# A change to a kernel

A Trainium2 kernel in Tile for eight cores. Each change is traced through the code before it is run; then its result is given, and at the end why.

## The kernel

This version passes the check below.

~~~python
import concourse.bass as bass
import concourse.tile as tile
from concourse import mybir
from concourse.masks import make_identity
BF = mybir.dt.bfloat16
F32 = mybir.dt.float32
U32 = mybir.dt.uint32
ALU = mybir.AluOpType
AF = mybir.ActivationFunctionType
D = 192
I = 384
NS = 16
R = 48
T = 64
TOK = 128
HID = 512
E = 8
EPS = 1e-5
def input_shard_spec():
    return {"x": (("core_a", "core_b", "hbm"), None, None, None)}
def _windows(src2d, rows):
    return [src2d[0:rows, 0:128], src2d[0:rows, 64:192]]
def kernel(tc, ins, outs):
    nc = tc.nc
    x = ins["x"]
    proj_w, proj_b, pos = ins["L0_tok_proj_w"], ins["L0_tok_proj_b"], ins["L0_tok_pos_emb"]
    in_proj_w, conv_w, conv_b = ins["L0_attn_in_proj_w"], ins["L0_attn_conv_w"], ins["L0_attn_conv_b"]
    x_proj_w, dt_proj_w, dt_proj_b = ins["L0_attn_x_proj_w"], ins["L0_attn_dt_proj_w"], ins["L0_attn_dt_proj_b"]
    A_log, Dp, out_proj_w = ins["L0_attn_A_log"], ins["L0_attn_D"], ins["L0_attn_out_proj_w"]
    alpha, fg = ins["L0_attn_alpha"], ins["L0_attn_feature_gating"]
    gate_w = ins["L0_ffn_gate_w"]
    w1, w2, w3 = ins["L0_ffn_w1"], ins["L0_ffn_w2"], ins["L0_ffn_w3"]
    ws1, ws2, ws3 = ins["L0_ffn_ws1"], ins["L0_ffn_ws2"], ins["L0_ffn_ws3"]
    out = outs[0]
    with (
        tc.sbuf_pool(name="const", bufs=1) as cp,
        tc.sbuf_pool(name="work", bufs=1) as wp,
        tc.sbuf_pool(name="rot", bufs=3) as rp,
        tc.psum_pool(name="psA", bufs=6) as pq,
        tc.psum_pool(name="psB", bufs=2) as pgen,
        tc.manual_schedule(),
    ):
        def q(name, shape=(128, 512), dt=F32):
            return pq.tile(list(shape), dt, name=name, tag="q")
        def gen(name, shape, dt=F32):
            return pgen.tile(list(shape), dt, name=name, tag="gen")
        ident = cp.tile([128, 128], BF, name="ident")
        make_identity(nc, ident[:])
        def warm(n, t=None):
            t = q("warm") if t is None else t
            for _ in range(n):
                nc.tensor.matmul(t[:, 0:128], lhsT=ident[:], rhs=ident[:], start=True, stop=True)
        xs = wp.tile([64, 8, 8, 16], BF, name="xs")
        nc.sync.dma_start(out=xs[:].rearrange("r p w q -> r (p w q)"), in_=x[:, :, :, :].rearrange("b c h w -> (b c h w)").rearrange("(r f) -> r f", f=1024))
        nc.scalar.preload_act_table_set("natural_log_exp_and_others")
        cw_s = cp.tile([128, 3, 4], BF, name="cw_s")
        nc.scalar.dma_start(out=cw_s[:], in_=conv_w[:, 0, :].rearrange("(c p) k -> p c k", p=128))
        alog_s = cp.tile([128, 3, NS], BF, name="alog_s")
        nc.scalar.dma_start(out=alog_s[:], in_=A_log.rearrange("(c p) k -> p c k", p=128))
        posb = cp.tile([65, D], BF, name="posb")
        nc.gpsimd.dma_start(out=posb[0:64, :], in_=pos[0])
        nc.gpsimd.dma_start(out=posb[64:65, :], in_=proj_b[None, :])
        dtw_s = cp.tile([128, 3, R], BF, name="dtw_s")
        nc.gpsimd.dma_start(out=dtw_s[:], in_=dt_proj_w.rearrange("(c p) k -> p c k", p=128))
        xpn = cp.tile([R, I], BF, name="xpn")
        nc.gpsimd.dma_start(out=xpn[:], in_=x_proj_w[0:R, :])
        cb_s = cp.tile([128, 3], BF, name="cb_s")
        nc.gpsimd.dma_start(out=cb_s[:], in_=conv_b.rearrange("(c p) -> p c", p=128))
        gw_s = cp.tile([E, D], BF, name="gw_s")
        projT = cp.tile([128, 4, D], BF, name="projT")
        nc.sync.dma_start_transpose(out=projT[:], in_=proj_w[:, :])
        inT = cp.tile([128, 2, 2 * I], BF, name="inT")
        for j, win in enumerate(_windows(in_proj_w, 2 * I)):
            nc.sync.dma_start_transpose(out=inT[:, j:j + 1, :], in_=win)
        xpT = cp.tile([128, 3, R + 2 * NS], BF, name="xpT")
        nc.sync.dma_start_transpose(out=xpT[:], in_=x_proj_w[:, :])
        def chan(eng, src, name):
            t = cp.tile([128, 3], BF, name=name)
            eng.dma_start(out=t[:], in_=src.rearrange("(c p) -> p c", p=128))
            return t
        dtb_s = chan(nc.gpsimd, dt_proj_b[:], "dtb_s")
        al_s = chan(nc.sync, alpha[:], "al_s")
        d_s = chan(nc.sync, Dp[:], "d_s")
        fg_s = chan(nc.sync, fg[:], "fg_s")
        nc.sync.dma_start(out=gw_s[:], in_=gate_w[:, :])
        def load_pair(a_t, srcs):
            for j in range(2):
                nc.sync.dma_start_transpose(out=a_t[:, j:j + 1, :], in_=srcs[j])
        sT1 = cp.tile([128, 2, HID], BF, name="sT1")
        load_pair(sT1, _windows(ws1, HID))
        sT3 = cp.tile([128, 2, HID], BF, name="sT3")
        load_pair(sT3, _windows(ws3, HID))
        w1T, w3T, w2T = [], [], []
        w1f = w1.rearrange("e h d -> (e h) d")
        w3f = w3.rearrange("e h d -> (e h) d")
        w2f = w2.rearrange("e d h -> (e d) h")
        e0 = 0
        for g, G in enumerate((4, 2, 2)):
            t1 = cp.tile([128, 2, G * HID], BF, name=f"t1_{g}")
            t3 = cp.tile([128, 2, G * HID], BF, name=f"t3_{g}")
            t2 = cp.tile([128, 4, G * D], BF, name=f"t2_{g}")
            load_pair(t1, _windows(w1f[e0 * HID:(e0 + G) * HID], G * HID))
            load_pair(t3, _windows(w3f[e0 * HID:(e0 + G) * HID], G * HID))
            if g == 0:
                sT2 = cp.tile([128, 4, D], BF, name="sT2")
                nc.sync.dma_start_transpose(out=sT2[:], in_=ws2[:, :])
                outT = cp.tile([128, 3, D], BF, name="outT")
                nc.sync.dma_start_transpose(out=outT[:], in_=out_proj_w[:, :])
            nc.sync.dma_start_transpose(out=t2[:], in_=w2f[e0 * D:(e0 + G) * D])
            for i in range(G):
                w1T.append(t1[:, :, i * HID:(i + 1) * HID])
                w3T.append(t3[:, :, i * HID:(i + 1) * HID])
                w2T.append(t2[:, :, i * D:(i + 1) * D])
            e0 += G
        w1T.append(sT1[:]); w3T.append(sT3[:]); w2T.append(sT2[:])
        def diag(out, vals, m):
            nc.gpsimd.affine_select(out=out, in_=vals.unsqueeze(2).to_broadcast([128, m, 128]), compare_op=ALU.is_equal, fill=0.0, base=0,
                                    pattern=[[0, m], [-1, 128]], channel_multiplier=1)
        eps_t = cp.tile([128, 1], F32, name="eps_t")
        nc.vector.memset(eps_t[:], EPS)
        one_t = cp.tile([128, 1], F32, name="one_t")
        nc.vector.memset(one_t[:], 1.0)
        euler = cp.tile([128, E], F32, name="euler")
        nc.vector.memset(euler[:], 2.718281828459045)
        ones = cp.tile([128, 128], BF, name="ones")
        nc.vector.memset(ones[:], 1.0)
        sel = cp.tile([65, 128], BF, name="sel")
        nc.vector.memset(sel[:], 1.0)
        hidpad = wp.tile([128, 3, 2, T + 3], BF, name="hidpad")
        nc.vector.memset(hidpad[:, :, :, 0:3], 0.0)
        c_s = wp.tile([128, 128], BF, name="c_s")
        nc.vector.memset(c_s[:], 0.0)
        xTs = []
        for nm in "12":
            t = wp.tile([128, 2, 128], BF, name="xT" + nm)
            nc.vector.memset(t[0:64, 1, :], 0.0)
            xTs.append(t)
        dA_t = []
        for i in range(4):
            t = wp.tile([128, 8, T], F32, name=f"dA{i}")
            nc.vector.memset(t[:, :, 0:1], 0.0)
            dA_t.append(t)
        for b in range(2):
            nc.vector.tensor_copy(out=sel[0:64, :].rearrange("p (r b m) -> p r b m", r=2, b=2)[:, :, b, :], in_=ident[0:64, 0:64].rearrange("p (m r) -> p r m", r=2))
        pid = cp.tile([64, 2, 32], BF, name="pid")
        nc.vector.tensor_copy(out=pid[:], in_=ident[0:64, 0:64].rearrange("p (g h) -> p h g", h=2))
        csel = cp.tile([128, NS, 128], BF, name="csel")
        nc.vector.tensor_copy(out=csel[:], in_=ident[:, 64:64 + NS].unsqueeze(2).to_broadcast([128, NS, 128]))
        warm(20)
        PTps = [q(f"PTp{r}", [128, 2, 4, 32]) for r in range(2)]
        xr = wp.tile([64, 8, 8, 16], BF, name="xr")
        for a in range(2):
            nc.vector.tensor_copy(out=xr[:, 4 * a:4 * a + 4].rearrange("r w p q -> r p w q"), in_=xs[:, :, 4 * a:4 * a + 4, :])
            for r in range(2):
                for j in range(2):
                    nc.tensor.matmul(PTps[r][:, a, 2 * j:2 * j + 2, :], lhsT=xr[:, 4 * a + 2 * r + j].rearrange("r p q -> r (p q)"), rhs=pid[:], start=True, stop=True)
        PT = wp.tile([128, 4, 128], BF, name="PT")
        for r in range(2):
            (nc.vector.tensor_copy, nc.scalar.copy)[r](out=PT[:, :, r * 64:(r + 1) * 64].rearrange("f k (g a) -> f k g a", a=2), in_=PTps[r][:].rearrange("f a k g -> f k g a"))
        mps = [q("mp", [128, I]) for _ in range(3)]
        dwp = gen("dwp", [R, 3, 128], BF)
        h0p = gen("h0p", [128, D])
        def embed(p, stop):
            nc.tensor.matmul(p[:], lhsT=sel[:], rhs=posb[:], start=True, stop=False)
            for k in range(4):
                nc.tensor.matmul(p[:], lhsT=PT[:, k, :], rhs=projT[:, k, :], start=False, stop=(stop and k == 3))
        warm(4, h0p)
        embed(h0p, True)
        Aex = cp.tile([128, 2, NS], BF, name="Aex")
        nc.scalar.activation(out=Aex[:], in_=alog_s[:, 0:2, :], func=AF.Exp)
        Aex2 = cp.tile([128, NS], F32, name="Aex2")
        nc.scalar.activation(out=Aex2[:], in_=alog_s[:, 2, :], func=AF.Exp)
        warm(2, mps[0])
        for c in range(3):
            nc.tensor.transpose(dwp[:, c, :], dtw_s[:, c, :], ident[:])
        warm(9, mps[0])
        dwT = cp.tile([R, I], BF, name="dwT")
        Cwd = cp.tile([128, 12, 128], BF, name="Cwd")
        diag(Cwd[:], cw_s[:].rearrange("p c k -> p (c k)"), 12)
        Cbd = cp.tile([128, 3, 128], BF, name="Cbd")
        diag(Cbd[:], cb_s[:], 3)
        Adiag = cp.tile([128, 3, NS, 128], BF, name="Adiag")
        for c in range(2):
            diag(Adiag[:, c], Aex[:, c, :], NS)
        Mdt = cp.tile([128, 3, I], BF, name="Mdt")
        iota_i = cp.tile([128, E], mybir.dt.int32, name="iota_i")
        nc.gpsimd.iota(iota_i[:], pattern=[[1, E]], base=0, channel_multiplier=0)
        iota_f = cp.tile([128, E], F32, name="iota_f")
        nc.gpsimd.tensor_copy(out=iota_f[:], in_=iota_i[:])
        def layernorm(src, dst, nm, between=lambda: None):
            st = wp.tile([128, 6], F32, name="st" + nm)
            nc.vector.bn_stats(out=st[:], in_=src)
            hc = wp.tile([128, D], F32, name="h" + nm)
            nc.scalar.copy(out=hc[:], in_=src)
            mv = wp.tile([128, 2], F32, name="mv" + nm)
            nc.vector.bn_aggr(out=mv[:], in_=st[:])
            between()
            lv = wp.tile([128, 1], F32, name="lv" + nm)
            nc.scalar.activation(out=lv[:], in_=mv[:, 1:2], func=AF.Ln, bias=eps_t[:])
            rs = wp.tile([128, 1], F32, name="rs" + nm)
            nc.scalar.activation(out=rs[:], in_=lv[:], func=AF.Exp, scale=-0.5)
            nc.scalar.preload_act_table_set("silu_and_others")
            nc.vector.tensor_scalar(out=dst, in0=hc[:], scalar1=mv[:, 0:1], scalar2=rs[:], op0=ALU.subtract, op1=ALU.mult)
            return hc
        def transpose_x(xn, i):
            p = [(gen if i + j == 0 else q)(f"xTp{i}{j}", [128, 128], BF) for j in range(2)]
            nc.tensor.transpose(p[0][:], xn[:, 0:128], ident[:])
            nc.tensor.transpose(p[1][:], xn[:, 64:192], ident[:])
            s = xTs[i]
            nc.vector.tensor_copy(out=s[:, 0, :], in_=p[0][:])
            nc.vector.tensor_copy(out=s[64:128, 1, :], in_=p[1][64:128, :])
            return s
        xn = wp.tile([128, D], BF, name="xn")
        layernorm(h0p[:], xn[:], "1", lambda: nc.vector.tensor_copy(out=dwT[:], in_=dwp[:].rearrange("r c i -> r (c i)")))
        for c in range(3):
            nc.tensor.matmul(mps[c][:], lhsT=xpn[:, c * 128:(c + 1) * 128], rhs=dwT[:], start=True, stop=True)
            nc.scalar.copy(out=Mdt[:, c, :], in_=mps[c][:])
        xT = transpose_x(xn, 0)
        for c in range(3):
            hp = (gen if c == 2 else q)("hidp", [128, 128])
            for j in range(2):
                nc.tensor.matmul(hp[:], lhsT=inT[:, j, c * 128:(c + 1) * 128], rhs=xT[:, j, :], start=(j == 0), stop=(j == 1))
            nc.vector.tensor_copy(out=hidpad[:, c, :, 3:3 + T].rearrange("p b (m r) -> p r b m", r=2), in_=hp[:].rearrange("p (r b m) -> p r b m", r=2, b=2))
        gatep = gen("gatep", [128, 3, 128])
        for c in range(3):
            cc = 3 + c
            for j in range(2):
                nc.tensor.matmul(gatep[:, c, :], lhsT=inT[:, j, cc * 128:(cc + 1) * 128], rhs=xT[:, j, :], start=(j == 0), stop=(j == 1))
        sg = wp.tile([128, 3, 2, 2, T // 2], BF, name="sg")
        nc.scalar.activation(out=sg[:].rearrange("p c r b m -> p c (r b m)"), in_=gatep[:], func=AF.Silu)
        hB = wp.tile([128, 3, 128], BF, name="hB")
        for c in range(3):
            cvp = q("convp", [128, 2, T])
            for k in range(4):
                nc.tensor.matmul(cvp[:], lhsT=Cwd[:, c * 4 + k, :], rhs=hidpad[:, c, :, k:k + T], start=(k == 0), stop=False)
            nc.tensor.matmul(cvp[:], lhsT=Cbd[:, c, :], rhs=ones[:].rearrange("p (b t) -> p b t", b=2), start=False, stop=True)
            nc.scalar.activation(out=hB[:, c, :], in_=cvp[:].rearrange("p b t -> p (b t)"), func=AF.Silu)
        nc.scalar.preload_act_table_set("natural_log_exp_and_others")
        dtb_f = cp.tile([128, 3], F32, name="dtb_f")
        nc.vector.tensor_copy(out=dtb_f[:], in_=dtb_s[:])
        for n in range(NS):
            nc.vector.tensor_scalar(out=Adiag[:, 2, n, :], in0=ident[:], scalar1=Aex2[:, n:n + 1], scalar2=None, op0=ALU.mult)
        dt = wp.tile([128, 3, 2, T], BF, name="dt")
        u = wp.tile([128, 3, 128], BF, name="u")
        vm = wp.tile([128, 3, 128], F32, name="vm")
        ev = wp.tile([128, 3, 128], F32, name="ev")
        b_s = wp.tile([128, NS], F32, name="b_s")
        dtps = []
        for c in range(3):
            dp = q("dtp", [128, 128])
            for k in range(3):
                nc.tensor.matmul(dp[:], lhsT=Mdt[:, k, c * 128:(c + 1) * 128], rhs=hB[:, k, :], start=(k == 0), stop=(k == 2))
            dtps.append(dp)
            if c == 0:
                bp = gen("bp", [128, NS])
                for k in range(3):
                    nc.tensor.matmul(bp[:], lhsT=hB[:, k, :], rhs=xpT[:, k, R:R + NS], start=(k == 0), stop=(k == 2))
        cpp = gen("cpp", [R + 2 * NS, 128])
        for k in range(3):
            nc.tensor.matmul(cpp[:], lhsT=xpT[:, k, :], rhs=hB[:, k, :], start=(k == 0), stop=(k == 2))
        def sp_in(c):
            nc.vector.tensor_scalar(out=vm[:, c, :], in0=dtps[c][:], scalar1=dtb_f[:, c:c + 1], scalar2=20.0, op0=ALU.add, op1=ALU.min)
        def sp_act(cs):
            nc.scalar.activation(out=ev[:, cs, :], in_=vm[:, cs, :], func=AF.Exp)
            nc.scalar.activation(out=ev[:, cs, :], in_=ev[:, cs, :], func=AF.Ln, bias=one_t[:])
        def sp_dt(c):
            nc.vector.scalar_tensor_tensor(out=dt[:, c].rearrange("p b t -> p (b t)"), in0=dtps[c][:], scalar=dtb_f[:, c:c + 1], in1=ev[:, c, :], op0=ALU.add, op1=ALU.max)
        def sp_al(c):
            nc.vector.tensor_tensor(out=dt[:, c, :, T - 1], in0=dt[:, c, :, T - 1], in1=al_s[:, c:c + 1].to_broadcast([128, 2]), op=ALU.mult)
        def sp_u(c):
            nc.vector.tensor_tensor(out=u[:, c, :], in0=dt[:, c].rearrange("p b t -> p (b t)"), in1=hB[:, c, :], op=ALU.mult)
        uT = wp.tile([128, 3, 128], BF, name="uT")
        ups = {}
        def u_tr(c):
            ups[c] = q("up", [128, 128], BF)
            nc.tensor.transpose(ups[c][:], u[:, c, :], ident[:])
        def u_ev(c):
            (nc.vector.tensor_copy if c == 0 else nc.scalar.copy)(out=uT[:, c, :], in_=ups[c][:])
        Bd = wp.tile([128, NS, 128], BF, name="Bd")
        Dd = cp.tile([128, 3, 128], BF, name="Dd")
        Cb = wp.tile([128, NS, 128], BF, name="Cb")
        sgC = wp.tile([128, 4, 2, 64], BF, name="sgC")
        def emit_C(k):
            t = q("Cp", [128, 4, 128])
            for n in range(4):
                nc.tensor.matmul(t[:, n, :], lhsT=csel[:, k * 4 + n, :], rhs=c_s[:], start=True, stop=True)
            (nc.vector.tensor_copy if k == 3 else nc.scalar.copy)(out=Cb[:, k * 4:(k + 1) * 4, :], in_=t[:])
        yB = wp.tile([128, 3, 128], BF, name="yB")
        units = [(c, h) for c in range(3) for h in range(4)]
        dbs, prs, yps = {}, {}, {}
        def zmm(i):
            c, h = units[i]
            zt = q("zt")
            for n in range(4):
                nc.tensor.matmul(zt[:, n * 128:(n + 1) * 128], lhsT=Adiag[:, c, h * 4 + n, :],
                                 rhs=dt[:, c].rearrange("p b t -> p (b t)"), start=True, stop=True)
            dA = dA_t[i % 4]
            nc.scalar.activation(out=dA[:, :, 1:T], in_=zt[:].rearrange("p (m t) -> p m t", t=T)[:, :, 1:T], func=AF.Exp, scale=-1.0)
        def dbmm(i):
            c, h = units[i]
            db = q("db")
            nc.tensor.matmul(db[:], lhsT=uT[:, c, :], rhs=Bd[:, h * 4:h * 4 + 4, :].rearrange("p n t -> p (n t)"), start=True, stop=True)
            dbs[i] = db
        def scan(i, ns=slice(0, 4)):
            if i not in prs:
                prs[i] = (rp.tile([128, 4, 128], BF, name="S"), rp.tile([128, 4, 128], BF, name="pr"))
            S = prs[i][0][:, ns, :]
            nc.vector.tensor_tensor_scan(out=S.rearrange("p n t -> p (n t)"), data0=dA_t[i % 4][:].rearrange("p (n b) t -> p n b t", b=2)[:, ns].rearrange("p n b t -> p (n b t)"),
                                         data1=dbs[i][:].rearrange("p (n t) -> p n t", n=4)[:, ns, :].rearrange("p n t -> p (n t)"), initial=0.0, op0=ALU.mult, op1=ALU.add)
        def prod(i, ns=slice(0, 4), eng=nc.gpsimd):
            S, pr = prs[i]
            h = units[i][1]
            if i < 11:
                eng.tensor_tensor(out=pr[:, ns, :], in0=S[:, ns, :], in1=Cb[:, h * 4:h * 4 + 4, :][:, ns, :], op=ALU.mult)
            else:
                eng.tensor_tensor(out=pr[:, ns, :].rearrange("p n (r g) -> p n r g", r=2), in0=S[:, ns, :].rearrange("p n (g r) -> p n r g", r=2), in1=sgC[:, ns], op=ALU.mult)
        def ysum(i):
            c, h = units[i]
            if h == 0:
                yps[c] = gen("yp", [128, 128])
                nc.tensor.matmul(yps[c][:], lhsT=Dd[:, c, :], rhs=hB[:, c, :], start=True, stop=False)
            for n in range(4):
                nc.tensor.matmul(yps[c][:], lhsT=ident[:], rhs=prs[i][1][:, n, :], start=False, stop=(i in (3, 7, 10) and n == 3))
        def ygate(c):
            nc.vector.tensor_tensor(out=yB[:, c, :].rearrange("p (r b m) -> p r b m", r=2, b=2), in0=yps[c][:].rearrange("p (b m r) -> p r b m", b=2, r=2), in1=sg[:, c], op=ALU.mult)
        for c in range(3):
            sp_in(c)
            if c == 0:
                nc.vector.tensor_copy(out=b_s[:], in_=bp[:])
        nc.vector.tensor_copy(out=c_s[64:80, :], in_=cpp[64:80, :])
        warm(9)
        emit_C(3)
        warm(8)
        diag(Bd[:, 0:4], b_s[:, 0:4], 4)
        diag(Bd[:, 4:16], b_s[:, 4:16], 12)
        diag(Dd[:], d_s[:], 3)
        nc.gpsimd.tensor_tensor(out=sg[:, :, 1, :, T // 2 - 1], in0=sg[:, :, 1, :, T // 2 - 1], in1=fg_s[:].unsqueeze(2).to_broadcast([128, 3, 2]), op=ALU.mult)
        nc.gpsimd.tensor_tensor(out=sgC[:], in0=Cb[:, 12:16, :].rearrange("p n (g r) -> p n r g", r=2), in1=sg[:, 2].rearrange("p r b m -> p r (b m)").unsqueeze(1).to_broadcast([128, 4, 2, 64]), op=ALU.mult)
        sp_act(slice(0, 1))
        sp_act(slice(1, 3))
        sp_dt(0)
        sp_al(0)
        sp_u(0)
        zmm(0)
        u_tr(0)
        sp_dt(1)
        u_ev(0)
        dbmm(0)
        sp_al(1)
        sp_dt(2)
        sp_u(1)
        sp_al(2)
        sp_u(2)
        zmm(1)
        emit_C(0)
        scan(0)
        prod(0)
        dbmm(1)
        emit_C(1)
        scan(1)
        prod(1)
        zmm(2); dbmm(2)
        u_tr(1)
        u_tr(2)
        u_ev(1)
        u_ev(2)
        emit_C(2)
        zmm(3); dbmm(3)
        scan(2)
        prod(2)
        gwT = cp.tile([128, 2, E], BF, name="gwT")
        for i in range(3, 12):
            if i + 1 < 12:
                zmm(i + 1); dbmm(i + 1)
            ysum(i - 3)
            if i < 11:
                scan(i)
                prod(i, slice(0, 3 if i == 10 else 4))
            if i == 6:
                gwp = q("gwp", [128, 2, E], BF)
                nc.tensor.transpose(gwp[:, 0, :], gw_s[:, 0:128], ident[0:E, 0:E])
                nc.tensor.transpose(gwp[:, 1, :], gw_s[:, 64:192], ident[0:E, 0:E])
                nc.scalar.copy(out=gwT[:], in_=gwp[:])
            if i == 7:
                ygate(0)
            if i == 10:
                ygate(1)
        scan(11, slice(0, 2))
        prod(10, slice(3, 4), nc.vector)
        scan(11, slice(2, 4))
        for ns in (slice(0, 2), slice(2, 4)):
            prod(11, ns, nc.vector)
        ysum(9)
        op_ = gen("op_", [128, D])
        embed(op_, False)
        for c in range(2):
            nc.tensor.matmul(op_[:], lhsT=yB[:, c, :], rhs=outT[:, c, :], start=False, stop=False)
        warm(10)
        ysum(10)
        ygate(2)
        for n in range(4):
            nc.tensor.matmul(op_[:], lhsT=prs[11][1][:, n, :], rhs=outT[:, 2, :], start=False, stop=False)
        nc.tensor.matmul(op_[:], lhsT=yB[:, 2, :], rhs=outT[:, 2, :], start=False, stop=True)
        warm(18)
        xn2 = wp.tile([128, D], BF, name="xn2")
        h2 = layernorm(op_[:], xn2[:], "2")
        x2T = transpose_x(xn2, 1)
        lgp = gen("lgp", [128, E])
        for j in range(2):
            nc.tensor.matmul(lgp[:], lhsT=x2T[:, j, :], rhs=gwT[:, j, :], start=(j == 0), stop=(j == 1))
        lg = wp.tile([128, E], F32, name="lg")
        nc.vector.tensor_copy(out=lg[:], in_=lgp[:])
        m8 = wp.tile([128, 8], F32, name="m8")
        nc.vector.max(out=m8[:], in_=lg[:])
        ms = wp.tile([128, 8], F32, name="ms")
        nc.vector.tensor_scalar(out=ms[:], in0=m8[:], scalar1=m8[:, 0:1], scalar2=None, op0=ALU.subtract)
        e8 = wp.tile([128, 8], F32, name="e8")
        nc.gpsimd.tensor_tensor(out=e8[:], in0=euler[:], in1=ms[:], op=ALU.pow)
        ix = wp.tile([128, 8], U32, name="ix")
        nc.vector.max_index(out=ix[:], in_max=m8[:], in_values=lg[:])
        ixf = wp.tile([128, 2], F32, name="ixf")
        nc.vector.tensor_copy(out=ixf[:], in_=ix[:, 0:2])
        cwt = wp.tile([128, E], F32, name="cwt")
        zs = wp.tile([128, 1], F32, name="zs")
        s2 = wp.tile([128, 1], F32, name="s2")
        den = wp.tile([128, 1], F32, name="den")
        rec = wp.tile([128, 1], F32, name="rec")
        wt = wp.tile([128, 2], F32, name="wt")
        q0 = wp.tile([128, E], F32, name="q0")
        q1 = wp.tile([128, E], F32, name="q1")
        def gate1():
            nc.vector.reduce_sum(out=zs[:], in_=e8[:], axis=mybir.AxisListType.X)
            nc.vector.tensor_tensor(out=s2[:], in0=e8[:, 0:1], in1=e8[:, 1:2], op=ALU.add)
            nc.vector.scalar_tensor_tensor(out=den[:], in0=zs[:], scalar=1e-20, in1=s2[:], op0=ALU.mult, op1=ALU.add)
        def gate2():
            nc.vector.reciprocal(out=rec[:], in_=den[:])
        def gate3():
            nc.vector.tensor_scalar(out=wt[:], in0=e8[:, 0:2], scalar1=rec[:], scalar2=None, op0=ALU.mult)
            nc.vector.tensor_scalar(out=q0[:], in0=iota_f[:], scalar1=ixf[:, 0:1], scalar2=wt[:, 0:1], op0=ALU.is_equal, op1=ALU.mult)
            nc.vector.tensor_scalar(out=q1[:], in0=iota_f[:], scalar1=ixf[:, 1:2], scalar2=wt[:, 1:2], op0=ALU.is_equal, op1=ALU.mult)
            nc.vector.tensor_tensor(out=cwt[:], in0=q0[:], in1=q1[:], op=ALU.add)
        acc = wp.tile([128, D], F32, name="acc")
        mine = wp.tile([128, D], BF, name="mine")
        order = [8] + list(range(8))
        abs_, yp2s = {}, {}
        def up_mm(e, halves=(0,)):
            nh = 2 if e == 7 else 1
            w = HID // nh
            if halves[0] == 0:
                abs_[e] = []
            for k in halves:
                ab = [q(f"ab{a}") for a in range(2)]
                for a, wT in ((0, w1T[e]), (1, w3T[e])):
                    for m in range(w // 128):
                        ms_ = slice(k * w + m * 128, k * w + (m + 1) * 128)
                        for j in range(2):
                            nc.tensor.matmul(ab[a][:, m * 128:(m + 1) * 128], lhsT=wT[:, j, ms_], rhs=x2T[:, j, :], start=(j == 0), stop=(j == 1))
                abs_[e].append(ab)
        def act(e):
            hh = rp.tile([128, HID], BF, name="hh")
            sl = rp.tile([128, HID], BF, name="sl")
            w = HID // len(abs_[e])
            for k, ab in enumerate(abs_[e]):
                qs = slice(k * w, (k + 1) * w)
                nc.scalar.activation(out=sl[:, qs], in_=ab[0][:, 0:w], func=AF.Silu)
                nc.vector.tensor_tensor(out=hh[:, qs], in0=ab[1][:, 0:w], in1=sl[:, qs], op=ALU.mult)
            abs_[e] = hh
        def down_mm(e):
            hh = abs_[e]
            yp2 = q("yp3", [128, D]) if e == 7 else gen("yp2", [128, D])
            for m in range(4):
                nc.tensor.matmul(yp2[:], lhsT=hh[:, m * 128:(m + 1) * 128], rhs=w2T[e][:, m, :], start=(m == 0), stop=(m == 3))
            yp2s[e] = yp2
        def accum(e):
            if e == 8:
                nc.vector.tensor_tensor(out=acc[:], in0=yp2s[e][:], in1=h2[:], op=ALU.add)
                return
            dst = mine if e == 7 else acc
            nc.vector.scalar_tensor_tensor(out=dst[:], in0=yp2s[e][:], scalar=cwt[:, e:e + 1], in1=acc[:], op0=ALU.mult, op1=ALU.add)
        up_mm(8)
        act(8)
        up_mm(0)
        up_mm(1)
        down_mm(8)
        act(0)
        gate1()
        up_mm(2)
        down_mm(0)
        accum(8)
        gate2()
        act(1)
        gate3()
        accum(0)
        for e in range(1, 5):
            up_mm(e + 2)
            down_mm(e)
            act(e + 1)
            accum(e)
        up_mm(7, (0,))
        down_mm(5)
        up_mm(7, (1,))
        act(6)
        accum(5)
        act(7)
        down_mm(6)
        accum(6)
        down_mm(7)
        accum(7)
        every = wp.tile([64, 8, 2, D], BF, name="every")
        with tc.collective(replica_groups=[list(range(8))], shared_outs=[every[:]], sems=1) as cc:
            (recv,) = cc.sems
            inc = 0
            for r in range(2):
                inc += cc.remote_dma_broadcast_einops(every[:, :, r, :], mine[r * 64:(r + 1) * 64, :], remote_sem=recv, repeat="R p f -> S p R f")
            cc.wait_inc(recv, inc, acquire=[every[:]])
        of = out.rearrange("b (m r) d -> (b m) (r d)", r=2).rearrange("(k p) f -> p k f", p=64)
        nc.sync.dma_start(out=of, in_=every[:].rearrange("p k r d -> p k (r d)"))
~~~

## The check

Each version is built for the chip and then run in the instruction-level simulator with its race detector on. The run must end, and the outputs must be finite and agree with the reference within bounds. A version can fail by a data race, a semaphore race, a deadlock, NaN or inf, wrong values, a read of memory that it has not written, or a refusal by the build. The simulator fills memory that was never written with NaN and refuses most reads of bytes that still belong to an earlier tile. Tile gives a tile its slot at its first write; tiles of one tag take their slots in the order in which the code first writes them, while other ready work may be reordered; a deadlock over slots is found when the kernel is built. The race detector takes semaphore waits and drains, with what follows from them, as order. Queue order serves between TensorE's matmuls and transposes, except in the row-tile case below; on another engine it does not order a compute instruction's write after an earlier compute instruction's read, whatever the distance. It also counts as data races, when nothing orders them, two engines on one PSUM bank and 32-partition quadrant, reads included; two matmuls from different row tiles of one tiling mode into one bank and quadrant; and two Pool instructions in which different Q7 cores both read or both write the same 16 partitions, the cores being counted from each operand's start partition. A wait on an engine's compute instruction covers its earlier compute instructions. Most reads of SBUF or PSUM bytes last written under another tensor's name are refused, padding included.

## Change 1, to the kernel above

~~~diff
--- before.py
+++ after.py
@@ -64,21 +64,20 @@
         nc.gpsimd.dma_start(out=dtw_s[:], in_=dt_proj_w.rearrange("(c p) k -> p c k", p=128))
         xpn = cp.tile([R, I], BF, name="xpn")
         nc.gpsimd.dma_start(out=xpn[:], in_=x_proj_w[0:R, :])
-        cb_s = cp.tile([128, 3], BF, name="cb_s")
-        nc.gpsimd.dma_start(out=cb_s[:], in_=conv_b.rearrange("(c p) -> p c", p=128))
         gw_s = cp.tile([E, D], BF, name="gw_s")
         projT = cp.tile([128, 4, D], BF, name="projT")
         nc.sync.dma_start_transpose(out=projT[:], in_=proj_w[:, :])
         inT = cp.tile([128, 2, 2 * I], BF, name="inT")
         for j, win in enumerate(_windows(in_proj_w, 2 * I)):
             nc.sync.dma_start_transpose(out=inT[:, j:j + 1, :], in_=win)
-        xpT = cp.tile([128, 3, R + 2 * NS], BF, name="xpT")
-        nc.sync.dma_start_transpose(out=xpT[:], in_=x_proj_w[:, :])
         def chan(eng, src, name):
             t = cp.tile([128, 3], BF, name=name)
             eng.dma_start(out=t[:], in_=src.rearrange("(c p) -> p c", p=128))
             return t
-        dtb_s = chan(nc.gpsimd, dt_proj_b[:], "dtb_s")
+        cb_s = chan(nc.sync, conv_b[:], "cb_s")
+        dtb_s = chan(nc.sync, dt_proj_b[:], "dtb_s")
+        xpT = cp.tile([128, 3, R + 2 * NS], BF, name="xpT")
+        nc.sync.dma_start_transpose(out=xpT[:], in_=x_proj_w[:, :])
         al_s = chan(nc.sync, alpha[:], "al_s")
         d_s = chan(nc.sync, Dp[:], "d_s")
         fg_s = chan(nc.sync, fg[:], "fg_s")
@@ -166,10 +165,10 @@
                 nc.tensor.matmul(p[:], lhsT=PT[:, k, :], rhs=projT[:, k, :], start=False, stop=(stop and k == 3))
         warm(4, h0p)
         embed(h0p, True)
-        Aex = cp.tile([128, 2, NS], BF, name="Aex")
-        nc.scalar.activation(out=Aex[:], in_=alog_s[:, 0:2, :], func=AF.Exp)
-        Aex2 = cp.tile([128, NS], F32, name="Aex2")
-        nc.scalar.activation(out=Aex2[:], in_=alog_s[:, 2, :], func=AF.Exp)
+        Aex = cp.tile([128, 3, NS], BF, name="Aex")
+        nc.scalar.activation(out=Aex[:], in_=alog_s[:], func=AF.Exp)
+        Aex2 = cp.tile([128, NS // 2], F32, name="Aex2")
+        nc.scalar.activation(out=Aex2[:], in_=alog_s[:, 2, 0:NS // 2], func=AF.Exp)
         warm(2, mps[0])
         for c in range(3):
             nc.tensor.transpose(dwp[:, c, :], dtw_s[:, c, :], ident[:])
@@ -177,11 +176,12 @@
         dwT = cp.tile([R, I], BF, name="dwT")
         Cwd = cp.tile([128, 12, 128], BF, name="Cwd")
         diag(Cwd[:], cw_s[:].rearrange("p c k -> p (c k)"), 12)
+        Adiag = cp.tile([128, 3, NS, 128], BF, name="Adiag")
+        diag(Adiag[:, 0], Aex[:, 0, :], NS)
         Cbd = cp.tile([128, 3, 128], BF, name="Cbd")
         diag(Cbd[:], cb_s[:], 3)
-        Adiag = cp.tile([128, 3, NS, 128], BF, name="Adiag")
-        for c in range(2):
-            diag(Adiag[:, c], Aex[:, c, :], NS)
+        diag(Adiag[:, 1], Aex[:, 1, :], NS)
+        diag(Adiag[:, 2, NS // 2:], Aex[:, 2, NS // 2:], NS // 2)
         Mdt = cp.tile([128, 3, I], BF, name="Mdt")
         iota_i = cp.tile([128, E], mybir.dt.int32, name="iota_i")
         nc.gpsimd.iota(iota_i[:], pattern=[[1, E]], base=0, channel_multiplier=0)
@@ -238,7 +238,7 @@
         nc.scalar.preload_act_table_set("natural_log_exp_and_others")
         dtb_f = cp.tile([128, 3], F32, name="dtb_f")
         nc.vector.tensor_copy(out=dtb_f[:], in_=dtb_s[:])
-        for n in range(NS):
+        for n in range(NS // 2):
             nc.vector.tensor_scalar(out=Adiag[:, 2, n, :], in0=ident[:], scalar1=Aex2[:, n:n + 1], scalar2=None, op0=ALU.mult)
         dt = wp.tile([128, 3, 2, T], BF, name="dt")
         u = wp.tile([128, 3, 128], BF, name="u")
@@ -284,7 +284,7 @@
             t = q("Cp", [128, 4, 128])
             for n in range(4):
                 nc.tensor.matmul(t[:, n, :], lhsT=csel[:, k * 4 + n, :], rhs=c_s[:], start=True, stop=True)
-            (nc.vector.tensor_copy if k == 3 else nc.scalar.copy)(out=Cb[:, k * 4:(k + 1) * 4, :], in_=t[:])
+            nc.scalar.copy(out=Cb[:, k * 4:(k + 1) * 4, :], in_=t[:])
         yB = wp.tile([128, 3, 128], BF, name="yB")
         units = [(c, h) for c in range(3) for h in range(4)]
         dbs, prs, yps = {}, {}, {}
@@ -329,15 +329,15 @@
                 nc.vector.tensor_copy(out=b_s[:], in_=bp[:])
         nc.vector.tensor_copy(out=c_s[64:80, :], in_=cpp[64:80, :])
         warm(9)
-        emit_C(3)
-        warm(8)
         diag(Bd[:, 0:4], b_s[:, 0:4], 4)
         diag(Bd[:, 4:16], b_s[:, 4:16], 12)
         diag(Dd[:], d_s[:], 3)
         nc.gpsimd.tensor_tensor(out=sg[:, :, 1, :, T // 2 - 1], in0=sg[:, :, 1, :, T // 2 - 1], in1=fg_s[:].unsqueeze(2).to_broadcast([128, 3, 2]), op=ALU.mult)
-        nc.gpsimd.tensor_tensor(out=sgC[:], in0=Cb[:, 12:16, :].rearrange("p n (g r) -> p n r g", r=2), in1=sg[:, 2].rearrange("p r b m -> p r (b m)").unsqueeze(1).to_broadcast([128, 4, 2, 64]), op=ALU.mult)
         sp_act(slice(0, 1))
         sp_act(slice(1, 3))
+        emit_C(3)
+        warm(8)
+        nc.gpsimd.tensor_tensor(out=sgC[:], in0=Cb[:, 12:16, :].rearrange("p n (g r) -> p n r g", r=2), in1=sg[:, 2].rearrange("p r b m -> p r (b m)").unsqueeze(1).to_broadcast([128, 4, 2, 64]), op=ALU.mult)
         sp_dt(0)
         sp_al(0)
         sp_u(0)
@@ -373,9 +373,11 @@
             if i + 1 < 12:
                 zmm(i + 1); dbmm(i + 1)
             ysum(i - 3)
+            if i >= 10:
+                warm(7)
             if i < 11:
                 scan(i)
-                prod(i, slice(0, 3 if i == 10 else 4))
+                prod(i)
             if i == 6:
                 gwp = q("gwp", [128, 2, E], BF)
                 nc.tensor.transpose(gwp[:, 0, :], gw_s[:, 0:128], ident[0:E, 0:E])
@@ -386,18 +388,18 @@
             if i == 10:
                 ygate(1)
         scan(11, slice(0, 2))
-        prod(10, slice(3, 4), nc.vector)
         scan(11, slice(2, 4))
-        for ns in (slice(0, 2), slice(2, 4)):
-            prod(11, ns, nc.vector)
+        prod(11, slice(0, 2))
+        prod(11, slice(2, 4), nc.vector)
         ysum(9)
         op_ = gen("op_", [128, D])
         embed(op_, False)
         for c in range(2):
             nc.tensor.matmul(op_[:], lhsT=yB[:, c, :], rhs=outT[:, c, :], start=False, stop=False)
-        warm(10)
+        warm(4)
         ysum(10)
         ygate(2)
+        warm(3)
         for n in range(4):
             nc.tensor.matmul(op_[:], lhsT=prs[11][1][:, n, :], rhs=outT[:, 2, :], start=False, stop=False)
         nc.tensor.matmul(op_[:], lhsT=yB[:, 2, :], rhs=outT[:, 2, :], start=False, stop=True)
~~~

### Trace

1. Hunks in order.
 - Loads: `cb_s` and `dtb_s` go from the Pool queue to `chan(nc.sync, ...)`, ahead of `xpT`.
 - `Aex` becomes [128,3,16] BF; `Aex2` becomes [128,8] F32.
 - `Adiag` is declared before `Cbd`; row 2, n 8..15, is built by `diag` on Pool.
 - The DVE loop for row 2 shrinks to n 0..7.
 - `emit_C`: every copy is now `nc.scalar.copy`.
 - `emit_C(3)`, `warm(8)` and the `sgC` product move after both `sp_act` calls.
 - The loop gains `warm(7)` at i = 10 and 11 (tag "q"); `prod(10)` runs whole on Pool.
 - Tail: `prod(11, slice(0, 2))` on Pool, `prod(11, slice(2, 4), nc.vector)` on DVE; `warm(10)` becomes `warm(4)` and `warm(3)`.

2. Loads. `t = cp.tile([128, 3], BF, name=name)` gives cb_s the shape and name it had. Could `name` leave several tiles sharing one bufs=1 slot? al_s, d_s and fg_s already come from the same line and are all live together later, so the tag is not shared by the variable `t`. Could a HWDGE load need a cast, which the Trainium skill reserves for the GpSimd queue? The input dtypes are not printed. However, x, conv_w, A_log, alpha, D, feature_gating and every weight go to BF tiles over sync or scalar queues, so bf16 inputs are strongly indicated; conv_b and dt_proj_b being different would be an odd exception. Ordinary DMAs between transposes on one queue make no second transposing stream. Readers `diag(Cbd[:], cb_s[:], 3)` and the dtb_f copy come later in the code, and Tile waits on the DMA.

3. Aex and Adiag. `diag(Adiag[:, 2, NS // 2:], Aex[:, 2, NS // 2:], NS // 2)`: out is [128,8,128], vals [128,8], unsqueezed and broadcast to [128,8,128], pattern [[0,8],[-1,128]]. The value is p - col == 0, so column p keeps exp(A_log[p, n]). n 8..15 come from Pool, n 0..7 from `Aex2[:, n:n + 1]` with n at most 7, inside the [128,8] tile. Are all 48 diagonals written? Rows 0 and 1 by two calls of 16, row 2 by 8 + 8: yes. Rounding: previously F32 exp times one was rounded to BF on write; now exp is rounded to BF by the activation, then copied. The stored value is the same. Pool and DVE write disjoint column ranges of row 2. Bytes: Aex +32 per partition, Aex2 -32.

4. The `emit_C(3)` move. The q order is dtp0, dtp1, dtp2, warm, Cp, warm, zt0, up0, db0; sp_act creates no tile, so the order is unchanged. If slots rotate strictly, warm, Cp and warm take the three convp slots, released by the Silu reads of hB. zt0 would take dtp0, last read by `sp_dt(0)`, written before `zmm(0)`. up0 would take dtp1 and wait for `sp_dt(1)` on DVE, which reads ev, dtb_f and dtps[1]; none of these waits on `u_tr(0)`. No cycle.

5. Does the ACT copy make a cycle? ACT runs four sp_act instructions, then copy Cp. The sp_act inputs are vm from DVE `sp_in`. Cp needs c_s (DVE copy of cpp) and csel. sgC on Pool waits for that copy and for the fg product before it on sg. Nothing in that chain waits for sgC; its first readers are the two prod(11) halves. Cb rows 12..15 are read by `prod(3)`, long after. All four Cb groups are still written: emit_C(3), 0, 1, 2. A Copy on ACT reading PSUM and writing SBUF BF is legal, and copy is a filler function in every table set.

6. Added `warm(7)`. The q tiles near the end are zt9, db9 (made at i=8), zt10, db10 (i=9), zt11, db11 (i=10), then warm. With six slots, if they rotate strictly, the i=10 warm takes zt9's, released by exp(9). Under strict rotation the i=11 warm takes db9's, released by `scan(9)`, issued at i=9. `warm(4)` then takes zt10's; `warm(3)` takes db10's, released by `scan(10)` at i=10. `warm(18)` then takes zt11's; the two xTp tiles take later releases, db11 ending with `scan(11, slice(2, 4))`, which precedes them. Could PE stall on a slot whose release needs later PE work? scan(10) needs dbmm(10) and dA, plus an S slot freed by prod(7); all lie earlier. No.

7. Do the warm matmuls disturb open sums? yps[2] and op_ accumulate in gen banks, while warm writes q banks. The Trainium skill states that first_mm clears only the bank of its output, and two live tiles never share a bank. The warm tile is written by `ident` times `ident` and never read.

8. gen slots. bp, cpp, yp0, yp1, yp2, op_: yp2 at i=11 (ysum(8)) takes yp0's, freed by ygate(0) at i=7; op_ takes yp1's, freed by ygate(1) at i=10, after ysum(7). lgp takes yp2's after ygate(2). Unaltered by the change.

9. prod(10) and prod(11). `rot` has three buffers, so pr10 takes pr7's slot, read last by ysum(7), which stands before prod(10). S11 takes S8's, released by prod(8). pr11 takes pr8's, released by ysum(8) at i=11. Its first write is now Pool's `prod(11, slice(0, 2))`, and ysum(8) sits ahead on PE, so no wait goes round. Is Pool legal here? S, sgC and pr are SBUF BF; shapes are [128,2,2,64] on all three, with S strided by 2. Pool already runs sgC with a four-dimensional [128,4,2,64] pattern of that stride.

10. Races in the tail. Pool writes pr n 0..1 and DVE n 2..3, disjoint. Does scan(11, 2:4) write what Pool reads? S n 2..3 against n 0..1, disjoint. The second scan restarts with initial 0.0, and dA column 0 is zero for each block, so the split is neutral. All Pool operands start at partition 0, so each Q7 core keeps its own 16 partitions, in prod(10), prod(11), sgC and the new diag alike. Tile tracks the cross-engine reads: `lhsT=prs[11][1][:, n, :]` is read for n 0..3 after both halves.

11. Numbers. ysum(10) now reads pr10, wholly from Pool's same formula; i < 11 uses Cb, i = 11 uses sgC with sg already gated. Stop flags depend on i only. The tail order ysum(10), ygate(2), four pr11 matmuls, yB[2] with stop=True is kept.

12. Weighing. No fault was found. The riskiest new access is Pool's first write into pr11's slot, closed by `ysum(i - 3)` at i = 11, which releases pr8 without depending on it. Residual doubt rests on the unprinted bias dtypes and on slot handling of the extra warm tiles. The forecast is a pass.

Verdict before the run: it passes the check (chance of passing: 90 in 100).

### Result

The version passed the check.

## Why change 1 passed

A near version read memory that it had not written, or went out of bounds:

~~~text
concourse.bass_interp.WorkerFailure: Worker process crashed during simulation: 1 (exit code 1), 2 (exit code 1), 3 (exit code 1), 4 (exit code 1), 5 (exit code 1), 6 (exit code 1), 7 (exit code 1), 8 (exit code 1)
Worker 1 raised RuntimeError: Attempt to read data for sbuf tensor Cb_406 (id: 78) accessed memory that's uninitialized
(The other workers' errors are in this exception's `raised`, and on stderr.)
~~~

From that version to this one:

~~~diff
--- before.py
+++ after.py
@@ -334,9 +334,9 @@
         diag(Dd[:], d_s[:], 3)
         nc.gpsimd.tensor_tensor(out=sg[:, :, 1, :, T // 2 - 1], in0=sg[:, :, 1, :, T // 2 - 1], in1=fg_s[:].unsqueeze(2).to_broadcast([128, 3, 2]), op=ALU.mult)
-        nc.gpsimd.tensor_tensor(out=sgC[:], in0=Cb[:, 12:16, :].rearrange("p n (g r) -> p n r g", r=2), in1=sg[:, 2].rearrange("p r b m -> p r (b m)").unsqueeze(1).to_broadcast([128, 4, 2, 64]), op=ALU.mult)
         sp_act(slice(0, 1))
         sp_act(slice(1, 3))
         emit_C(3)
         warm(8)
+        nc.gpsimd.tensor_tensor(out=sgC[:], in0=Cb[:, 12:16, :].rearrange("p n (g r) -> p n r g", r=2), in1=sg[:, 2].rearrange("p r b m -> p r (b m)").unsqueeze(1).to_broadcast([128, 4, 2, 64]), op=ALU.mult)
         sp_dt(0)
         sp_al(0)
~~~

The easiest place to break was the moved `emit_C(3)`. It is the only writer of `Cb[:, 12:16, :]`, through `nc.scalar.copy(out=Cb[:, k * 4:(k + 1) * 4, :], in_=t[:])` with k = 3. The `sgC` product is the first reader of those rows.

Tile derives dependencies from the order in which the code issues instructions. A read issued before its only write therefore gets no wait on that write; the write is instead ordered after the read.

The near version differs only here. Its `nc.gpsimd.tensor_tensor(out=sgC[:], in0=Cb[:, 12:16, :]...` stood above the two `sp_act` calls, ahead of `emit_C(3)`. The message says that a read of `Cb_406` met uninitialized memory, with all eight workers crashing. That product is the only `Cb` reader issued before the `emit_C` call that writes its rows, and its place is the only difference from the version that passed, so it is the refused read.

In the passing version the product follows `emit_C(3)` and `warm(8)`, so Pool waits for the ScalarE copy. The feature-gating update of `sg` still precedes it, and the readers of `sgC`, the two `prod(11, ...)` halves, come far later. The ordering rule comes from Tile's tracking of access history; the refusal comes from the message.

On a chip. No chip run of this version is shown, and a pass in the simulator leaves that open.

The trace in hindsight. The forecast was right. Step 5 decided it: it has the `sgC` product wait for the Cp copy and behind the `sg` update. It does not say that this wait exists only because `emit_C(3)` precedes the product in the code, and step 12 names pr11's slot as the riskiest access instead.

Three details are false, though none bears on the forecast. Step 2 says that every weight goes over the sync or scalar queues, but `dt_proj_w` is loaded only by `nc.gpsimd.dma_start(out=dtw_s[:]...`. Step 4 speaks of Silu reads of hB, but those Silus read the convp tiles and write hB. Step 11 says that stop flags depend on i only, but `stop=(i in (3, 7, 10) and n == 3)` depends on n too. Step 4 lists db0 but does not follow it: under strict rotation it takes dtp2's slot, freed by `sp_dt(2)`, printed after `dbmm(0)`. That read needs no db0, so "No cycle" stands. Step 2 rests on input dtypes that are not printed, and step 4 on assumed strict rotation. The pass settles for this check the bias loads on the sync queue and the extra warm tiles.

To carry over. When a producer helper such as `emit_C(3)` is moved later in a Tile kernel, list every reader of the bytes it writes and check that each one is still issued after it; a reader left above gets no wait on the write and, where the helper is the only writer of those bytes, reads unwritten memory.
